# A change to a kernel

A Trainium2 kernel in Tile. Each change is traced through the code before it is run; then its result is given, and at the end why.

## The inputs

From the reference program:

~~~python
kernel_name = 'mk_adaln_attn_ffn_d1_seqx_r4_c226a1'
~~~

The reference program's inputs, by name, type and shape:

~~~text
x: float32 [8, 512, 256]
cond_1024: float32 [8, 256]
L0_cond_gate_w: float32 [768, 4]
L0_cond_gate_b: float32 [4]
L0_cond_time_w: float32 [256, 8]
L0_cond_time_b: float32 [8]
L0_cond_ew1: float32 [4, 256, 1024]
L0_cond_eb1: float32 [4, 1024]
L0_cond_ew2: float32 [4, 1024, 256]
L0_cond_eb2: float32 [4, 256]
L0_cond_sw1: float32 [256, 1024]
L0_cond_sb1: float32 [1024]
L0_cond_sw2: float32 [1024, 256]
L0_cond_sb2: float32 [256]
L0_attn_Wq: float32 [256, 512]
L0_attn_Wk: float32 [256, 512]
L0_attn_Wv: float32 [256, 512]
L0_attn_betas: float32 [1, 8, 1, 64]
L0_attn_Wo: float32 [512, 256]
L0_cond2_w_q: float32 [256, 256]
L0_cond2_b_q: float32 [256]
L0_cond2_w_k: float32 [256, 256]
L0_cond2_b_k: float32 [256]
L0_cond2_w_v: float32 [256, 256]
L0_cond2_b_v: float32 [256]
L0_cond2_w_o: float32 [256, 256]
L0_cond2_b_o: float32 [256]
L0_cond2_w_f1: float32 [256, 1024]
L0_cond2_b_f1: float32 [1024]
L0_cond2_w_f2: float32 [1024, 256]
L0_cond2_b_f2: float32 [256]
L0_cond2_w_ada: float32 [256, 1536]
L0_cond2_b_ada: float32 [1536]
L0_ffn_wqkv: float32 [2, 256, 1536]
L0_ffn_q_scale: float32 [2, 64]
L0_ffn_k_scale: float32 [2, 64]
L0_ffn_wo: float32 [2, 512, 256]
L0_ffn_ln_g: float32 [2, 256]
L0_ffn_ln_b: float32 [2, 256]
L0_ffn_w1: float32 [2, 256, 1364]
L0_ffn_b1: float32 [2, 1364]
L0_ffn_w2: float32 [2, 682, 256]
L0_ffn_b2: float32 [2, 256]
~~~

## The kernel

This version passes the check below. Parts that the changes do not touch are left out, as marked.

~~~python
import math
from contextlib import ExitStack
import numpy as np
import concourse.bass as bass
import concourse.tile as tile
from concourse import mybir
from concourse.masks import make_identity
from concourse._compat import with_exitstack
F32 = mybir.dt.float32
BF16 = mybir.dt.bfloat16
AF = mybir.ActivationFunctionType
ALU = mybir.AluOpType
AX = mybir.AxisListType
PSUM = bass.MemoryType.PSUM
P = 128
NB, SEQ, DIM = 8, 512, 256
NT = SEQ // P
NE, HID = 4, 1024
TOPK = 2
NFC = HID // P
HEAD, WRIST = SEQ // 3, 2 * (SEQ // 3)
AH, ADK, NSEG = 8, 64, 8
CH, CHD = 16, 16
LH, LDK = 8, 64
GHID = int(DIM * 4 * 2 / 3)
# ... lines 26 to 29 left out
BETA_RATIO = _beta(CHD / 2, 0.5) / _beta(DIM / 2, 0.5)
EPS = 1e-7
MAX_TANH = float(np.float32(1.0 - 1e-5))
MAX_LEN = math.atanh(MAX_TANH)
E_ROW = 4 * HID + NFC
C_BF1 = 0
C_LAYER = C_BF1 + NFC
LAYER_COLS = 4 + 2 * NGC
N_COLS = C_LAYER + 2 * LAYER_COLS
class Core:
    def __init__(self, tc):
        self.tc, self.nc = tc, tc.nc
    def mm(self, out, lhsT, rhs, start=True, stop=True):
        self.nc.tensor.matmul(out, lhsT=lhsT, rhs=rhs, start=start, stop=stop)
    def tr(self, out, in_):
        n = in_.shape[0]
        self.nc.tensor.transpose(out, in_, self.ident[:n, :n])
HOLD = "hold"
def pipeline(tasks):
    tasks, live, hold = iter(tasks), [], False
    while True:
        if not hold:
            live += [t for t in [next(tasks, None)] if t is not None]
        if not live:
            return
        said = [(t, next(t, StopIteration)) for t in live]
        live = [t for t, r in said if r is not StopIteration]
        hold = any(r is HOLD for _, r in said)
# ... lines 58 to 65 stand in the diff
    make_identity(nc, k.ident)
    nc.vector.memset(k.ones, 1.0)
    nc.vector.memset(k.mhalf, -0.5)
    k.cols = pool.tile([P, N_COLS], F32, name="cols")
def load_x(k, A):
    for b in range(NB):
        eng = k.nc.sync if b % 2 == 0 else k.nc.scalar
        eng.dma_start(
            out=k.X[:, b * NT : (b + 1) * NT, :],
            in_=A["x"][b].rearrange("(t p) d -> p t d", p=P),
# ... lines 76 to 82 stand in the diff
    with tc.tile_pool(name="c0", bufs=1, side="right") as p, tc.tile_pool(
        name="c0ps", bufs=1, space=PSUM
    ) as ps:
        cond = p.tile([NB, DIM], F32, name="cond")
        gsum = p.tile([P, NT, 3], F32, name="gsum")
        gw = p.tile([P, 3, 2, NE], F32, name="gw")
# ... lines 89 to 94 stand in the diff
            (gsum, "cst_gsum"),
            (gw, "gate_w"),
            (tw, "time_w"),
            (rows, "rows0"),
# ... lines 99 to 101 left out
        ):
            nc.gpsimd.dma_start(out=t, in_=A[n])
        sil = p.tile([NB, DIM], F32, name="sil")
        nc.scalar.activation(sil, cond, AF.Silu)
        cT_ps = ps.tile([P, 2, 2, NB], F32, name="cT_ps")
        for kc in range(2):
            k.tr(cT_ps[:, 0, kc, :], cond[:, kc * P : (kc + 1) * P])
            k.tr(cT_ps[:, 1, kc, :], sil[:, kc * P : (kc + 1) * P])
        cT = p.tile([P, 2, 2, NB], F32, name="cT")
        nc.vector.tensor_copy(cT, cT_ps)
        for i in range(3):
            ada_ps = ps.tile([NB, 2 * DIM], F32, name="ada_ps", tag="ada", bufs=2)
            sl = slice(i * 2 * DIM, (i + 1) * 2 * DIM)
# ... lines 115 to 124 stand in the diff
                for t in range(NT):
                    k.mm(
                        agg_ps[:, kc, b, :],
                        k.X[:, b * NT + t, kc * P : (kc + 1) * P],
# ... lines 129 to 134 left out
        mod_ps = ps.tile([NB, 3 * NE], F32, name="mod_ps")
        for i in range(6):
            k.mm(mod_ps[:, :NE], agg[:, i % 2, i // 2, :], gw[:, i // 2, i % 2, :], i == 0, False)
        k.mm(mod_ps[:, :NE], k.ones[:1, :NB], rows[:, :NE], False, True)
        for kc in range(2):
            k.mm(mod_ps[:, NE:], cT[:, 1, kc, :], tw[:, kc, :], kc == 0, False)
        k.mm(mod_ps[:, NE:], k.ones[:1, :NB], rows[:, NE : 3 * NE], False, True)
# ... lines 142 to 144 left out
        nc.vector.scalar_tensor_tensor(
            lg, mod[:, NE : 2 * NE], 1.0, mod[:, :NE], ALU.add, ALU.mult
# ... lines 147 to 150 left out
        sc = p.tile([NB, NE], F32, name="sc")
        nc.scalar.activation(sc, lg, AF.Exp, bias=st[:, 0:1])
# ... lines 153 to 203 left out
def mixture(k, A, wS, pw, eb2, mask5):
    nc, tc = k.nc, k.tc
    with tc.tile_pool(name="a", bufs=2, side="right") as p, tc.tile_pool(
        name="aps", bufs=1, space=PSUM
    ) as ps:
        ones = p.tile([P, SEQ], F32, name="ones_row", bufs=1)
# ... lines 210 to 229 left out
                tp = ps.tile([P, SEQ], F32, tag="tp", name="tp", bufs=1)
# ... lines 231 to 236 left out
            py = [ps.tile([P, SEQ], F32, tag="py", name="py", bufs=4) for _ in range(2)]
# ... lines 238 to 272 left out
def memory_attention(k, wB, betas):
# ... lines 274 to 279 left out
    with tc.tile_pool(name="b", bufs=2) as p, tc.tile_pool(
        name="bps", bufs=2, space=PSUM
    ) as ps:
        gate = p.tile([P, 2, AH * ADK], F32, name="gate", bufs=1)
# ... lines 284 to 296 left out
        T = {}
        def big(name):
            return ps.tile([P, 1024], F32, tag="big", name=name, bufs=3)
        def small(name):
            return ps.tile([P, 512], F32, tag="small", name=name, bufs=2)
# ... lines 302 to 306 left out
        def project(b):
            qT = p.tile([P, np_, SEQ], F32, tag="qT", name="qT", bufs=1)
            kT = p.tile([P, np_, SEQ], F32, tag="kT", name="kT", bufs=1)
# ... lines 310 to 314 left out
            def flip(pair, skT):
                tp = small("skt")
                for t in range(NT):
                    k.tr(tp[:, t * P : (t + 1) * P], skT[:, t * P : (t + 1) * P])
                nc.scalar.copy(
                    sk[:, :, pair * P : (pair + 1) * P], tp.rearrange("p (t f) -> p t f", t=NT)
                )
            for pair in range(np_):
                f = slice(pair * P, (pair + 1) * P)
                for w, dst in ((wk, kT), (wq, qT)):
                    pp = small("proj")
# ... lines 326 to 336 left out
            for t in range(NT):
                pp = small("projv")
                for kc in range(2):
                    k.mm(pp, xT[:, kc, t * P : (t + 1) * P], wv[:, kc, :], kc == 0, kc == 1)
                v2 = pp.rearrange("p (a h d) -> p a h d", a=np_, h=2)
# ... lines 342 to 369 left out
        def attend(b, t):
            qT, kT, sqT = T[b]
            sc = big("sc").rearrange("p (h q) -> p h q", h=2)[:, :, : np_ * 64]
            sc = sc.rearrange("p h (a j) -> p h a j", a=np_)
# ... lines 374 to 416 left out
            nc.scalar.copy(prT[:, :4], tp[:, :4])
            nc.scalar.copy(prT[:, 4:], tp[:, 4:])
            yield
            dot = big("dot").rearrange("p (h j) -> p h j", h=AH)
            for h in range(AH):
                k.mm(dot[:, h, :65], prT[:, h, :], v1[b % 2][:, t, h, :])
# ... lines 423 to 425 left out
            nc.vector.tensor_mul(
                d, dot[:, :, :64], rl.unsqueeze(2).to_broadcast([P, AH, 64])
# ... lines 428 to 433 left out
            for c in range(4):
                k.tr(tp[:, c * P : (c + 1) * P], att[:, c * P : (c + 1) * P])
            nc.vector.tensor_copy(attT, tp.rearrange("p (c t) -> p c t", c=4))
            yield
            o = small("o")[:, :DIM]
            for c in range(4):
# ... lines 440 to 445 stand in the diff
                for t in range(NT):
                    yield attend(b, t)
        pipeline(tasks())
def rsqrt(nc, x, y, t):
    bits = lambda a: a.bitcast(mybir.dt.int32)
    nc.vector.tensor_scalar(bits(y), bits(x), -0.5, float(0x5F3759DF), ALU.mult, ALU.add)
    for _ in range(3):
        nc.vector.tensor_mul(t, x, y)
# ... lines 454 to 464 stand in the diff
        nc.vector.tensor_scalar_max(c, n2, EPS * EPS)
        if w <= NT:
            nc.gpsimd.tensor_tensor(r, c, self.k.mhalf.to_broadcast([P, w]), ALU.pow)
        else:
            rsqrt(nc, c, r, self.new(w, f"{tag}t"))
        return c, r
    def length(self, n2, tag):
        c, r = self.inverse(n2, tag)
# ... lines 473 to 481 stand in the diff
        n, r = self.length(n2, "lg")
        y, y2, a, b, m, s = (self.new(w, f"log{i}") for i in range(6))
        nc.vector.tensor_scalar_min(y, n, MAX_TANH)
        nc.scalar.activation(a, y, AF.Ln, bias=1.0, scale=1.0)
        nc.scalar.activation(b, y, AF.Ln, bias=1.0, scale=-1.0)
        nc.vector.tensor_sub(a, a, b)
        nc.vector.tensor_mul(y2, y, y)
        nc.vector.tensor_scalar(s, y2, 1.0 / 11, 1.0 / 9, ALU.mult, ALU.add)
        for d in (7, 5, 3, 1):
            nc.vector.tensor_mul(s, s, y2)
            nc.vector.tensor_scalar_add(s, s, 1.0 / d)
        nc.vector.tensor_mul(s, s, y)
        nc.vector.tensor_scalar(m, y, 0.2, None, ALU.is_lt)
        nc.vector.scalar_tensor_tensor(s, a, -0.5, s, ALU.mult, ALU.add)
        nc.vector.tensor_mul(s, s, m)
        nc.vector.scalar_tensor_tensor(s, a, 0.5, s, ALU.mult, ALU.add)
        nc.vector.tensor_mul(s, s, r)
        return s
def hyperbolic(k, wC, rows):
    nc, tc = k.nc, k.tc
    D = DIM
    wqkv = wC[:, : 6 * D].rearrange("p (c f) -> p c f", c=2)
    wo = wC[:, 6 * D : 8 * D].rearrange("p (c f) -> p c f", c=2)
    w1 = wC[:, 8 * D : 16 * D].rearrange("p (c f) -> p c f", c=2)
    w2 = wC[:, 16 * D :].rearrange("p (c f) -> p c f", c=NFC)
    b_qkv, b_o, b_f2 = rows[:, : 3 * D], rows[:, 3 * D : 4 * D], rows[:, 4 * D :]
    nq = CH // 4
# ... lines 509 to 542 stand in the diff
            g = nm.log(x2)
            a = nm.new(NT, "ln_a")
            r = nm.new(NT, "ln_r")
            nc.vector.tensor_mul(a, g, g)
            nc.vector.tensor_mul(a, a, var)
# ... lines 548 to 554 stand in the diff
                    v[:, t, :], xs[t], mean[:, t : t + 1], r[:, t : t + 1], ALU.subtract, ALU.mult
                )
# ... lines 557 to 566 stand in the diff
                tp = gen("flip")
# ... lines 568 to 584 stand in the diff
            nc.vector.tensor_mul(n3, n3, a2)
            n, r = nm.length(n3, "j_l")
            nc.scalar.activation(s, n, AF.Tanh)
            nc.vector.tensor_mul(s, s, r)
            nc.vector.tensor_mul(s, s, f)
            nc.vector.tensor_mul(n3, s, s)
            nc.vector.tensor_mul(n3, n3, a2)
            nc.vector.tensor_mul(xa, xa, s)
            nc.vector.tensor_scalar(e, xa, 2.0, 1.0, ALU.mult, ALU.add)
            nc.vector.tensor_scalar(cb, x2, -1.0, 1.0, ALU.mult, ALU.add)
            nc.vector.tensor_mul(cb, cb, s)
            nc.vector.tensor_mul(s, x2, n3)
            nc.vector.tensor_add(s, s, e)
            nc.vector.tensor_scalar_max(s, s, EPS)
            nc.vector.reciprocal(s, s)
# ... lines 600 to 623 stand in the diff
                    pp = gen("qkv")[:, : hi - lo]
                    for kc in range(2):
                        k.mm(pp, vT[:, kc, t * P : (t + 1) * P], wqkv[:, kc, lo:hi], kc == 0, kc == 1)
# ... lines 627 to 681 stand in the diff
                    )
# ... lines 683 to 703 stand in the diff
                        s = ps.tile([P, 2, SEQ], F32, tag="s", name="s", bufs=2)
# ... lines 705 to 734 stand in the diff
            nc.vector.reduce_sum(o2, h2.rearrange("p (t h) -> p t h", h=CH), AX.X)
# ... lines 736 to 764 stand in the diff
                for kc in range(2):
                    k.mm(pp, w1[:, kc, fc * P : (fc + 1) * P], vT[:, kc, :], kc == 0, kc == 1)
# ... lines 767 to 816 stand in the diff
    I, D = LH * LDK, DIM
    tail = GHID - (NGC - 1) * P
    with tc.tile_pool(name="d", bufs=1) as p, tc.tile_pool(
        name="dsm", bufs=2
    ) as sm, tc.tile_pool(name="dps", bufs=1, space=PSUM) as ps:
        win32 = p.tile([P, 2 * P], F32, tag="scl", name="win32")
        nc.gpsimd.dma_start(out=win32, in_=A["cst_win"])
# ... lines 824 to 827 left out
        nc.vector.tensor_copy(identb, k.ident)
        W, S = {}, {}
        def big(name):
            return ps.tile([P, 1024], F32, tag="big", name=name, bufs=3)
        def small(name):
            return ps.tile([P, 512], F32, tag="small", name=name, bufs=2)
        def load_attention(l):
            wqkv = p.tile([P, 2, 3 * I], F32, tag="wqkv", name="wqkv")
            nc.sync.dma_start(out=wqkv, in_=A["w_qkv"][l].rearrange("p (c f) -> p c f", c=2))
            wo = p.tile([P, 4, D], F32, tag="wo", name="wo", bufs=2)
            nc.scalar.dma_start(
                out=wo, in_=A["w_d"][l][:, : 4 * D].rearrange("p (c f) -> p c f", c=4)
            )
            rot = p.tile([P, NT, 4 * LDK], F32, tag="rot", name="rot")
            nc.gpsimd.dma_start(out=rot, in_=A["cst_rot"].rearrange("p t a b d -> p t (a b d)"))
            scl = p.tile([P, 4 * LDK], F32, tag="scl", name="scl")
            nc.gpsimd.dma_start(out=scl, in_=A["qk_scale"][l].to_broadcast([P, 4 * LDK]))
# ... lines 845 to 848 left out
        def load_ffn(l):
            w = p.tile([P, 4 * GHID + NGC * D], F32, tag="w12", name="w12")
            nc.sync.dma_start(out=w, in_=A["w_d"][l][:, 4 * D :])
            b2 = p.tile([P, D], F32, tag="b2", name="b2", bufs=2)
            nc.scalar.dma_start(out=b2, in_=A["rows_d"][l].to_broadcast([P, D]))
# ... lines 854 to 856 left out
        def project(l, b):
            wqkv, rot = W["qkv", l], W["rot", l]
            hT = p.tile([P, 2, SEQ + 1], F32, tag="hT", name="hT")
            nc.gpsimd.memset(hT[:, 1, 0:1], 0.0)
            for kc in range(2):
                tp = small("hTp")
# ... lines 863 to 869 stand in the diff
            qkT = p.tile([P, 2 * np_, SEQ], F32, tag="qkT", name="qkT")
            v = p.tile([P, NT, I], F32, tag="v", name="v", bufs=2)
            S[l, b] = qkT, v
            todo = []
            def flip(t, qk):
                tp = big("qkTp").rearrange("p (c t) -> p c t", c=2 * np_)
                for c in range(2 * np_):
                    k.tr(tp[:, c, :], qk[:, c * P : (c + 1) * P])
                nc.scalar.copy(qkT[:, :np_, t * P : (t + 1) * P], tp[:, :np_])
                nc.vector.tensor_copy(qkT[:, np_:, t * P : (t + 1) * P], tp[:, np_:])
            def tmp(name):
                return p.tile([P, 2 * I], F32, tag="tmp", name=name, bufs=3)
            heads = lambda a: a.rearrange("p (s h d) -> p s h d", s=2, h=LH)
            for t in range(NT):
                pp = big("qk")
                pv = small("v")
                for i, o in enumerate((pp[:, :I], pp[:, I:], pv)):
                    for kc in range(2):
                        k.mm(
# ... lines 889 to 897 left out
                sq = tmp("sq")
# ... lines 899 to 929 left out
        def attend(l, b, t):
            qkT, v = S[l, b]
# ... lines 932 to 937 left out
            for half in range(2):
                sc = big("sc").rearrange("p (h a j) -> p h a j", h=2, a=2)[:, :, :, : nw * P]
# ... lines 940 to 959 left out
                for a in range(2):
                    pair = 2 * half + a
                    for h in range(2):
                        nc.scalar.activation(
# ... lines 964 to 966 left out
                            bias=nmx[:, pair, h : h + 1],
                            accum_out=l_sum[:, pair, h : h + 1],
# ... lines 969 to 972 left out
            for half in range(nw):
# ... lines 974 to 976 left out
                dst = prT[:, half * LH : (half + 1) * LH]
                nc.vector.tensor_copy(dst[:, :4], tp[:, :4])
                nc.scalar.copy(dst[:, 4:], tp[:, 4:])
            rl = sm.tile([P, LH], F32, tag="rl", name="rl")
# ... lines 981 to 983 left out
            for h in range(LH):
                for w in range(nw):
                    k.mm(
# ... lines 987 to 993 left out
            nc.vector.tensor_mul(o, po, rl.unsqueeze(2).to_broadcast([P, LH, LDK]))
# ... lines 995 to 997 left out
            oT = p.tile([P, 4, P], F32, tag="oT", name="oT")
            for c in range(4):
                k.tr(tp[:, c * P : (c + 1) * P], o[:, c * P : (c + 1) * P])
            nc.vector.tensor_copy(oT, tp.rearrange("p (c t) -> p c t", c=4))
            yield
# ... lines 1003 to 1017 stand in the diff
            bn = sm.tile([P, NT, 2, 6], F32, tag="bn", name="bn")
            mv = sm.tile([P, NT, 2], F32, tag="mv", name="mv")
            for t in range(NT):
                nc.vector.bn_stats(bn[:, t, 0, :], y[:, t, :P])
                nc.vector.bn_stats(bn[:, t, 1, :], h[:, t, P:])
                nc.vector.bn_aggr(mv[:, t, :], bn[:, t])
            rs = sm.tile([P, 2, NT], F32, tag="rs", name="rs")
            nc.vector.tensor_scalar_add(rs[:, 0, :], mv[:, :, 1], 1e-5)
            nc.gpsimd.tensor_tensor(
                rs[:, 1, :], rs[:, 0, :], k.mhalf.to_broadcast([P, NT]), ALU.pow
            )
            for t in range(NT):
                for o, i in ((h[:, t, :P], y[:, t, :P]), (h[:, t, P:], h[:, t, P:])):
                    nc.vector.tensor_scalar(
                        o, i, mv[:, t, 0:1], rs[:, 1, t : t + 1], ALU.subtract, ALU.mult
# ... lines 1033 to 1035 left out
            for kc in range(2):
                tp = small("hnTp")
                for t in range(NT):
                    k.tr(tp[:, t * P : (t + 1) * P], h[:, t, kc * P : (kc + 1) * P])
# ... lines 1040 to 1044 left out
            for c in range(NGC):
                n = P if c < NGC - 1 else tail
                pp = big("ag")
                for i in range(2):
                    lo = i * GHID + c * P
                    for kc in range(2):
                        k.mm(
                            pp[:n, i * SEQ : (i + 1) * SEQ],
                            w1[:, kc, lo : lo + n],
# ... lines 1054 to 1058 left out
                nc.scalar.activation(
                    gl[:n], pp[:n, SEQ:], AF.Gelu, bias=cols(4 + NGC + c, n)
                )
                nc.vector.scalar_tensor_tensor(
                    g[:n, c, :], pp[:n, :SEQ], cols(4 + c, n), gl[:n], ALU.add, ALU.mult
# ... lines 1064 to 1066 left out
            for t in range(NT):
                pp = small("w2")[:, :D]
                for c in range(NGC):
                    n = P if c < NGC - 1 else tail
                    k.mm(
                        pp, g[:n, c, t * P : (t + 1) * P], w2[:n, c, :], c == 0, c == NGC - 1
                    )
# ... lines 1074 to 1083 stand in the diff
                load_ffn(1)
        def tasks():
            last = None
            for l in range(2):
# ... lines 1088 to 1094 left out
            yield iter((HOLD,) * 4)
            yield ffn(*last)
        load_attention(0)
        load_ffn(0)
        pipeline(tasks())
@with_exitstack
# ... lines 1101 to 1109 stand in the diff
                eb2 = pa.tile([NE + 1, DIM], F32, name="eb2")
                mask5 = pa.tile([NE + 1, SEQ], F32, name="mask5")
                for i, (lo, hi) in enumerate(((0, 2 * HID), (2 * HID, E_ROW))):
                    eng = nc.scalar if i % 2 else nc.sync
                    eng.dma_start(out=wS[:, lo:hi], in_=A["w_s"][:, lo:hi])
                conditioning(k, A, gate)
                nc.gpsimd.dma_start(out=eb2, in_=A["eb2"])
                nc.gpsimd.dma_start(out=mask5, in_=A["cst_mask5"])
                wB = pb.tile([P, 4096], F32, name="wB")
                betas = pb.tile([P, AH * ADK], F32, name="betas")
                nc.sync.dma_start(out=wB, in_=A["w_b"])
# ... lines 1121 to 1135 stand in the diff
    c = -(-r // P)
    out = np.zeros((c * P, n), w.dtype)
    out[:r] = w
    return out.reshape(c, P, n).transpose(1, 0, 2).reshape(P, c * n)
def _col(v):
    return _rows(v[:, None])
def _shape_constants():
    f32 = np.float32
    c = {}
    tok = np.arange(SEQ)
    hp = (tok < HEAD) | (tok >= WRIST)
    wp = tok >= HEAD
    g = np.stack([np.full(SEQ, 1 / SEQ), hp / hp.sum(), wp / wp.sum()], -1).astype(f32)
    c["cst_gsum"] = g.reshape(NT, P, 3).transpose(1, 0, 2)
    m = np.ones((NE + 1, SEQ), f32)
# ... lines 1151 to 1159 left out
    sc = ((half + 0.4 * LDK) / (1.4 * LDK)) ** ((t - SEQ // 2) / (P // 2))
# ... lines 1161 to 1221 left out
def kernel(**inputs):
# ... lines 1223 to 1225 left out
    arrays, A = {}, {}
    for n, a in _pack({n: np.asarray(v) for n, v in inputs.items()}).items():
        arrays[f"in_{n}_dram"] = a
        A[n] = nc.dram_tensor(
# ... lines 1230 to 1236 left out
~~~

## The check

Each version is built for the chip and then run in the instruction-level simulator with its race detector on. The run must end, and the outputs must be finite and agree with the reference within bounds. A version can fail by a data race, a semaphore race, a deadlock, NaN or inf, wrong values, a read of memory that it has not written, or a refusal by the build. The simulator fills memory that was never written with NaN and refuses most reads of bytes that still belong to an earlier tile. Tile gives a tile its slot at its first write; tiles of one tag take their slots in the order in which the code first writes them, while other ready work may be reordered; a deadlock over slots is found when the kernel is built. The race detector takes semaphore waits and drains, with what follows from them, as order. Queue order serves between TensorE's matmuls and transposes, except in the row-tile case below; on another engine it does not order a compute instruction's write after an earlier compute instruction's read, whatever the distance. It also counts as data races, when nothing orders them, two engines on one PSUM bank and 32-partition quadrant, reads included; two matmuls from different row tiles of one tiling mode into one bank and quadrant; and two Pool instructions in which different Q7 cores both read or both write the same 16 partitions, the cores being counted from each operand's start partition. A wait on an engine's compute instruction covers its earlier compute instructions. Most reads of SBUF or PSUM bytes last written under another tensor's name are refused, padding included.

## Change 1, to the kernel above

~~~diff
--- before.py
+++ after.py
@@ -58,8 +58,6 @@
 def persistent(k, pool):
     nc = k.nc
     k.X = pool.tile([P, NB * NT, DIM], F32, name="X")
-    k.Y = pool.tile([P, NB * NT, DIM], F32, name="Y")
-    k.ccT = k.Y.rearrange("p t d -> p (t d)").rearrange("p (b c n) -> p b c n", b=NB, c=2)
     k.ident = pool.tile([P, P], F32, name="ident")
     k.ones = pool.tile([NB, P], F32, name="ones")
     k.mhalf = pool.tile([P, 1], F32, name="mhalf")
@@ -76,7 +74,6 @@
         )
 def conditioning(k, A, gate):
     nc, tc = k.nc, k.tc
-    k.ada8 = gate.tile([NB, 6 * DIM], F32, name="ada8")
     k.pick = gate.tile([P, NB, TOPK, 4], F32, name="pick")
     k.erow = gate.tile([P, NB, TOPK], mybir.dt.int32, name="erow")
     k.w5T = gate.tile([NE + 1, NB], F32, name="w5T")
@@ -89,6 +86,7 @@
         tw = p.tile([P, 2, 2 * NE], F32, name="tw")
         rows = p.tile([1, 3 * NE + 6 * DIM], F32, name="rows0")
         wada = p.tile([P, 2, 6 * DIM], F32, name="wada")
+        ada8 = p.tile([NB, 6 * DIM], F32, name="ada8")
         num = p.tile([P, NE + 1], F32, name="num")
         for t, n in (
             (cond, "cond"),
@@ -115,10 +113,11 @@
             for kc in range(2):
                 k.mm(ada_ps, cT[:, 0, kc, :], wada[:, kc, sl], kc == 0, False)
             k.mm(ada_ps, k.ones[:1, :NB], rows[:, 3 * NE :][:, sl], False, True)
-            nc.vector.tensor_copy(k.ada8[:, sl], ada_ps)
+            nc.vector.tensor_copy(ada8[:, sl], ada_ps)
         for c in (1, 4):
             sl = slice(c * DIM, (c + 1) * DIM)
-            nc.vector.tensor_scalar_add(k.ada8[:, sl], k.ada8[:, sl], 1.0)
+            nc.vector.tensor_scalar_add(ada8[:, sl], ada8[:, sl], 1.0)
+        nc.sync.dma_start(out=k.ada, in_=ada8)
         agg_ps = ps.tile([P, 2, NB, 3], F32, name="agg_ps")
         for b in range(NB):
             for kc in range(2):
@@ -440,6 +439,7 @@
                 k.mm(o, attT[:, c, :], wo[:, c, :], c == 0, c == 3)
             x = k.X[:, b * NT + t, :]
             nc.vector.tensor_add(x, x, o)
+            nc.sync.dma_start(out=k.x1[b, t * P : (t + 1) * P, :], in_=x)
         def tasks():
             for b in range(NB):
                 yield project(b)
@@ -454,11 +454,11 @@
         nc.vector.scalar_tensor_tensor(t, t, -0.5, y, ALU.mult, ALU.mult)
         nc.vector.scalar_tensor_tensor(y, t, 1.5, y, ALU.add, ALU.mult)
 class Norms:
-    def __init__(self, k, pool):
-        self.k, self.pool = k, pool
+    def __init__(self, k, pool, name):
+        self.k, self.pool, self.name = k, pool, name
     def new(self, n, tag):
-        bufs = 1 if n > NT * CH else 2
-        return self.pool.tile([P, n], F32, tag=f"{tag}{n}", name=tag, bufs=bufs)
+        bufs = 1 if n > 3 * NT else 2
+        return self.pool.tile([P, n], F32, tag=f"{self.name}_{tag}{n}", name=tag, bufs=bufs)
     def inverse(self, n2, tag):
         nc, w = self.k.nc, n2.shape[1]
         c, r = self.new(w, f"{tag}c"), self.new(w, f"{tag}r")
@@ -473,9 +473,9 @@
         n = self.new(n2.shape[1], f"{tag}n")
         self.k.nc.vector.tensor_mul(n, c, r)
         return n, r
-    def shorten(self, n2, tag="sh"):
+    def shorten(self, n2, by=1.0, tag="sh"):
         _, r = self.inverse(n2, tag)
-        self.k.nc.vector.tensor_scalar(r, r, MAX_LEN, 1.0, ALU.mult, ALU.min)
+        self.k.nc.vector.tensor_scalar(r, r, MAX_LEN * by, by, ALU.mult, ALU.min)
         return r
     def log(self, n2):
         nc, w = self.k.nc, n2.shape[1]
@@ -509,34 +509,38 @@
     with tc.tile_pool(name="c", bufs=1, side="right") as p, tc.tile_pool(
         name="csm", bufs=2, side="right"
     ) as sm, tc.tile_pool(name="cps", bufs=1, space=PSUM) as ps:
-        nm = Norms(k, sm)
-        qk_tok = p.tile([P, 2, CH, 32], F32, name="qk_tok")
-        v_aug = p.tile([P, NT, CH, 32], F32, name="v_aug")
-        nc.gpsimd.memset(qk_tok, 0.0)
-        nc.gpsimd.memset(v_aug, 0.0)
-        nc.gpsimd.memset(v_aug[:, :, :, CHD : CHD + 1], 1.0)
+        qk_tok = [p.tile([P, 2, NT, 4, 32], F32, name=f"qk_tok{i}") for i in range(2)]
+        v_aug = [p.tile([P, NT, 4, 32], F32, name=f"v_aug{i}") for i in range(4)]
+        for i, t in enumerate(v_aug):
+            nc.gpsimd.memset(t, 0.0)
+            nc.gpsimd.memset(t[:, :, :, CHD : CHD + 1], 1.0)
+            if i < 2:
+                nc.vector.memset(qk_tok[i], 0.0)
         ones = p.tile([P, 1], F32, name="ones_col")
         nc.gpsimd.memset(ones, 1.0)
-        S = {}
+        S, Q = {}, {}
+        norms = {n: Norms(k, sm, n) for n in ("b", "m", "e")}
         def gen(name):
-            return ps.tile([P, 512], F32, tag="gen", name=name, bufs=2)
+            return ps.tile([P, 512], F32, tag="gen", name=name, bufs=3)
         def ada_rows(b, lo, n, tag):
-            hot = sm.tile([NB, P], F32, tag="hot", name="hot")
-            nc.vector.tensor_scalar_mul(hot, k.ones, k.ident[:NB, b : b + 1])
             out = p.tile([P, n, D], F32, tag=tag, name=tag)
-            for i in range(0, n, 2):
-                pp = gen("adab")
-                k.mm(pp, hot, k.ada8[:, (lo + i) * D : (lo + i + 2) * D])
-                nc.scalar.copy(out[:, i : i + 2, :], pp.rearrange("p (c d) -> p c d", c=2))
+            nc.sync.dma_start(
+                out=out.rearrange("p n d -> p (n d)"),
+                in_=k.ada[b : b + 1, lo * D : (lo + n) * D].to_broadcast([P, n * D]),
+            )
             return out
-        def modulated(xs, sh, sc):
-            bn = sm.tile([P, NT, 6], F32, tag="bn", name="bn")
-            mv = sm.tile([P, NT, 2], F32, tag="mv", name="mv")
+        def square_sum(src, out):
+            junk = p.tile([P, D], F32, tag="junk", name="junk", bufs=2)
+            nc.scalar.activation(junk, src, AF.Square, accum_out=out)
+        def modulated(nm, xs, sh, sc, v):
+            bn, mv = nm.new(NT * 6, "bn"), nm.new(NT * 2, "mv")
+            bn = bn.rearrange("p (t c) -> p t c", t=NT)
+            mv = mv.rearrange("p (t c) -> p t c", t=NT)
             for t in range(NT):
                 nc.vector.bn_stats(bn[:, t, :], xs[t])
                 nc.vector.bn_aggr(mv[:, t, :], bn[:, t, :])
             mean, var = mv[:, :, 0], mv[:, :, 1]
-            x2 = sm.tile([P, NT], F32, tag="x2", name="x2", bufs=4)
+            x2 = sm.tile([P, NT], F32, tag=f"{nm.name}_x2", name="x2", bufs=4)
             nc.vector.tensor_mul(x2, mean, mean)
             nc.vector.tensor_add(x2, x2, var)
             nc.vector.tensor_scalar_mul(x2, x2, float(D))
@@ -548,7 +552,7 @@
             nc.vector.tensor_scalar_add(a, a, 1e-6)
             nc.gpsimd.tensor_tensor(r, a, k.mhalf.to_broadcast([P, NT]), ALU.pow)
             nc.vector.tensor_mul(r, r, g)
-            v = p.tile([P, NT, D], F32, tag="v", name="v")
+            yield
             v2 = nm.new(NT, "v2")
             for t in range(NT):
                 nc.vector.tensor_scalar(
@@ -557,10 +561,9 @@
                 nc.gpsimd.tensor_mul(v[:, t, :], v[:, t, :], sc)
                 nc.gpsimd.tensor_add(v[:, t, :], v[:, t, :], sh)
                 square_sum(v[:, t, :], v2[:, t : t + 1])
-            return v, v2, x2
-        def square_sum(src, out):
-            junk = p.tile([P, D], F32, tag="junk", name="junk", bufs=2)
-            nc.scalar.activation(junk, src, AF.Square, accum_out=out)
+                if t % 2:
+                    yield
+            return v2, x2
         def flip(src, tag):
             out = p.tile([P, 2, SEQ], F32, tag=tag, name=tag)
             for kc in range(2):
@@ -568,17 +571,19 @@
                 for t in range(NT):
                     k.tr(tp[:, t * P : (t + 1) * P], src[:, t, kc * P : (kc + 1) * P])
                 nc.vector.tensor_copy(out[:, kc, :], tp)
+                yield
             return out
-        def joined(xs, x2, u, gate, ys):
-            u2, a2, xa = (nm.new(NT, f"j_{i}") for i in ("u2", "a2", "xa"))
-            for t in range(NT):
-                square_sum(u[:, t, :], u2[:, t : t + 1])
-                nc.gpsimd.tensor_mul(u[:, t, :], u[:, t, :], gate)
-                square_sum(u[:, t, :], a2[:, t : t + 1])
-                junk = p.tile([P, D], F32, tag="junkv", name="junkv")
-                nc.vector.tensor_mul(junk, u[:, t, :], xs[t])
-                nc.vector.reduce_sum(xa[:, t : t + 1], junk, AX.X)
-            yield
+        def sums(nm, t, xs, u, gate, acc):
+            u2, a2, xa = acc
+            square_sum(u[:, t, :], u2[:, t : t + 1])
+            nc.gpsimd.tensor_mul(u[:, t, :], u[:, t, :], gate)
+            square_sum(u[:, t, :], a2[:, t : t + 1])
+            junk = p.tile([P, D], F32, tag="junkv", name="junkv")
+            nc.vector.scalar_tensor_tensor(
+                junk, u[:, t, :], 1.0, xs[t], ALU.mult, ALU.mult, accum_out=xa[:, t : t + 1]
+            )
+        def joined(nm, xs, x2, u, acc):
+            u2, a2, xa = acc
             f = nm.shorten(u2)
             n3, s, e, cb = (nm.new(NT, f"j_{i}") for i in ("n3", "s", "e", "cb"))
             nc.vector.tensor_mul(n3, f, f)
@@ -600,24 +605,28 @@
             nc.vector.tensor_mul(cb, cb, s)
             nc.vector.tensor_add(e, e, n3)
             nc.vector.tensor_mul(e, e, s)
-            for t in range(NT):
-                nc.vector.tensor_scalar_mul(ys[t], xs[t], e[:, t : t + 1])
+            yield
+            for t in range(NT):
+                nc.scalar.activation(xs[t], xs[t], AF.Copy, scale=e[:, t : t + 1])
                 nc.vector.scalar_tensor_tensor(
-                    ys[t], u[:, t, :], cb[:, t : t + 1], ys[t], ALU.mult, ALU.add
-                )
+                    xs[t], u[:, t, :], cb[:, t : t + 1], xs[t], ALU.mult, ALU.add
+                )
+                if t % 2:
+                    yield
         def head_sums(src, out):
             sq = p.tile([P, src.shape[1]], F32, tag="sq", name="sq")
             nc.scalar.activation(sq, src, AF.Square)
             nc.vector.reduce_sum(out, sq.rearrange("p (h d) -> p h d", d=CHD), AX.X)
-        def before(b):
-            xs = [k.X[:, b * NT + t, :] for t in range(NT)]
+        def tiles(b):
+            return [k.X[:, b * NT + t, :] for t in range(NT)]
+        def begin(b):
+            nm = norms["b"]
             rows = ada_rows(b, 0, 2, "ada_a")
-            v, v2, x2 = modulated(xs, rows[:, 0, :], rows[:, 1, :])
-            yield
-            vT = flip(v, "vT")
+            v = p.tile([P, NT, D], F32, tag="v_b", name="v")
+            v2, x2 = yield from modulated(nm, tiles(b), rows[:, 0, :], rows[:, 1, :], v)
             f = nm.shorten(v2)
-            yield
-            u = p.tile([P, NT, 3 * D], F32, tag="wide", name="u")
+            vT = yield from flip(v, "vT_b")
+            u = p.tile([P, NT, 3 * D], F32, tag="u_b", name="u", bufs=2)
             h2 = nm.new(NT * 48, "h2")
             for t in range(NT):
                 for lo, hi in ((0, 512), (512, 768)):
@@ -627,55 +636,53 @@
                     nc.vector.scalar_tensor_tensor(
                         u[:, t, lo:hi], pp, f[:, t : t + 1], b_qkv[:, lo:hi], ALU.mult, ALU.add
                     )
+                    yield
                 head_sums(u[:, t, :], h2[:, t * 48 : (t + 1) * 48])
-                yield
             u2 = nm.new(NT * 3, "u2")
             nc.vector.reduce_sum(u2, h2.rearrange("p (s h) -> p s h", h=CH), AX.X)
-            cf = nm.new(NT * 3, "cf")
-            nc.vector.tensor_scalar_mul(cf, nm.shorten(u2), BETA_RATIO)
+            cf = nm.shorten(u2, BETA_RATIO)
             c2 = nm.new(NT * 3, "c2")
             nc.vector.tensor_mul(c2, cf, cf)
             h3 = h2.rearrange("p (s h) -> p s h", h=CH)
             wide = lambda a: a.unsqueeze(2).to_broadcast([P, NT * 3, CH])
             nc.vector.tensor_mul(h3, h3, wide(c2))
+            yield
             fh = nm.shorten(h2)
             fh3 = fh.rearrange("p (s h) -> p s h", h=CH)
             nc.vector.tensor_mul(fh3, fh3, wide(cf))
             S[b] = dict(u=u, fh=fh, x2=x2)
-        def heads(b):
-            u, fh = S[b]["u"], S[b]["fh"]
-            qT = p.tile([P, nq, SEQ], F32, tag="qT", name="qT")
-            kT = p.tile([P, nq, SEQ], F32, tag="kT", name="kT")
-            for t in range(NT):
-                for i, eng in enumerate((nc.vector, nc.gpsimd, nc.gpsimd)):
-                    dst = (qk_tok[:, 0], qk_tok[:, 1], v_aug[:, t])[i]
-                    fac = fh[:, t * 48 + i * CH : t * 48 + (i + 1) * CH]
-                    eng.tensor_mul(
-                        dst[:, :, :CHD],
-                        u[:, t, i * D : (i + 1) * D].rearrange("p (h d) -> p h d", d=CHD),
-                        fac.unsqueeze(2).to_broadcast([P, CH, CHD]),
-                    )
-                for i, dst in enumerate((qT, kT)):
-                    tp = gen("qkT")
-                    for a in range(nq):
-                        k.tr(
-                            tp[:, a * P : (a + 1) * P],
-                            qk_tok[:, i, 4 * a : 4 * a + 4, :].rearrange("p h d -> p (h d)"),
-                        )
-                    nc.scalar.copy(
-                        dst[:, :, t * P : (t + 1) * P], tp.rearrange("p (a t) -> p a t", a=nq)
-                    )
-            S[b].update(qT=qT, kT=kT)
-        def attention(b):
-            qT, kT = S[b]["qT"], S[b]["kT"]
-            o = p.tile([P, NT, D], F32, tag="o", name="o", bufs=2)
-            S[b]["o"] = o
+            yield
+        def heads(g):
+            b, a = divmod(g, nq)
+            u = S[b]["u"].rearrange("p t (i h d) -> p i t h d", i=3, d=CHD)
+            fac = S[b]["fh"].rearrange("p (t i h) -> p i t h", t=NT, i=3)
+            hs = slice(4 * a, 4 * a + 4)
+            tok, aug = qk_tok[g % 2], v_aug[g % 4]
+            Q[g] = []
+            for i, eng in enumerate((nc.vector, nc.gpsimd, nc.gpsimd)):
+                dst = aug if i == 2 else tok[:, i]
+                eng.tensor_mul(
+                    dst[:, :, :, :CHD],
+                    u[:, i, :, hs, :],
+                    fac[:, i, :, hs].unsqueeze(3).to_broadcast([P, NT, 4, CHD]),
+                )
+            for i, name in enumerate(("qT", "kT")):
+                tp = gen("qkT")
+                for t in range(NT):
+                    k.tr(
+                        tp[:, t * P : (t + 1) * P],
+                        tok[:, i, t, :, :].rearrange("p h d -> p (h d)"),
+                    )
+                dst = p.tile([P, SEQ], F32, tag=name, name=name, bufs=4)
+                nc.scalar.copy(dst, tp)
+                Q[g].append(dst)
+        def attention():
             pend, done = [], []
-            def values(a, jt, pts, oT):
+            def values(g, jt, pts, oT):
                 for h in range(4):
                     k.mm(
                         oT[32 * h : 32 * h + 32, :],
-                        v_aug[:, jt, 4 * a + h, :],
+                        v_aug[g % 4][:, jt, h, :],
                         pts[h // 2][:, h % 2, :],
                         jt == 0,
                         jt == NT - 1,
@@ -683,21 +690,26 @@
                 if jt == NT - 1:
                     oS = p.tile([P, SEQ], F32, tag="oS", name="oS", bufs=2)
                     nc.vector.tensor_copy(oS, oT)
-                    done.append((a, oS))
-            def finish(a, oS):
+                    done.append((g, oS))
+            def finish(g, oS):
+                b, a = divmod(g, nq)
                 tp = gen("oTok")
                 for t in range(NT):
                     k.tr(tp[:, t * P : (t + 1) * P], oS[:, t * P : (t + 1) * P])
                 tp = tp.rearrange("p (t h d) -> p t h d", t=NT, h=4)
                 rl = sm.tile([P, NT, 4], F32, tag="rl", name="rl")
                 nc.vector.reciprocal(rl, tp[:, :, :, CHD])
+                o = S[b]["o"][:, :, 4 * a * CHD : 4 * (a + 1) * CHD]
                 nc.vector.tensor_mul(
-                    o[:, :, 4 * a * CHD : 4 * (a + 1) * CHD].rearrange("p t (h d) -> p t h d", h=4),
+                    o.rearrange("p t (h d) -> p t h d", h=4),
                     tp[:, :, :, :CHD],
                     rl.unsqueeze(3).to_broadcast([P, NT, 4, CHD]),
                 )
-            for a in range(nq):
-                oT = ps.tile([P, SEQ], F32, tag="oT", name="oT", bufs=2)
+            for g in range(NB * nq):
+                if g % nq == 0:
+                    S[g // nq]["o"] = p.tile([P, NT, D], F32, tag="o", name="o", bufs=2)
+                qT, kT = Q[g]
+                oT = ps.tile([P, SEQ], F32, tag="oT", name="oT")
                 for jt in range(NT):
                     pts = []
                     for half in range(2):
@@ -705,30 +717,28 @@
                         for i in range(2):
                             h = 2 * half + i
                             r = slice(32 * h, 32 * h + CHD)
-                            k.mm(s[:, i, :], kT[r, a, jt * P : (jt + 1) * P], qT[r, a, :])
+                            k.mm(s[:, i, :], kT[r, jt * P : (jt + 1) * P], qT[r, :])
                         pt = p.tile([P, 2, SEQ], F32, tag="pt", name="pt", bufs=3)
                         nc.scalar.activation(pt, s, AF.Exp, scale=1.0 / math.sqrt(CHD))
                         pts.append(pt)
-                    pend.append((a, jt, pts, oT))
+                    pend.append((g, jt, pts, oT))
                     if len(pend) > 1:
                         values(*pend.pop(0))
                     if jt == 1 and done:
                         finish(*done.pop(0))
                     yield
-            for v in pend:
-                values(*v)
-            yield
+            values(*pend.pop(0))
             finish(*done.pop(0))
-        def after(b):
-            o, x2 = S[b]["o"], S[b]["x2"]
-            xs = [k.X[:, b * NT + t, :] for t in range(NT)]
-            ys = [k.Y[:, b * NT + t, :] for t in range(NT)]
-            rows = ada_rows(b, 2, 4, "ada_b")
+            yield
+        def middle(b):
+            nm, o, x2, xs = norms["m"], S[b]["o"], S[b]["x2"], tiles(b)
+            gate = ada_rows(b, 2, 1, "ada_m")[:, 0, :]
             h2 = nm.new(NT * CH, "oh2")
             for t in range(NT):
                 head_sums(o[:, t, :], h2[:, t * CH : (t + 1) * CH])
-            w = nm.new(NT * CH, "ow")
-            nc.vector.tensor_scalar_mul(w, nm.shorten(h2), 1.0 / BETA_RATIO)
+                if t % 2:
+                    yield
+            w = nm.shorten(h2, 1.0 / BETA_RATIO)
             nc.vector.tensor_mul(h2, h2, w)
             nc.vector.tensor_mul(h2, h2, w)
             o2 = nm.new(NT, "o2")
@@ -736,29 +746,34 @@
             f = nm.shorten(o2)
             w3 = w.rearrange("p (t h) -> p t h", h=CH)
             nc.vector.tensor_mul(w3, w3, f.unsqueeze(2).to_broadcast([P, NT, CH]))
-            o3 = o.rearrange("p t (h d) -> p (t h) d", d=CHD)
-            nc.gpsimd.tensor_mul(o3, o3, w.unsqueeze(2).to_broadcast([P, NT * CH, CHD]))
-            yield
-            oT = flip(o, "vT")
-            yield
-            u = p.tile([P, NT, D], F32, tag="u_out", name="u_out")
+            for i in range(2):
+                ts = slice(2 * i, 2 * i + 2)
+                o3 = o[:, ts, :].rearrange("p t (h d) -> p (t h) d", d=CHD)
+                w2c = w[:, 2 * i * CH : 2 * (i + 1) * CH]
+                eng = nc.gpsimd if i else nc.vector
+                eng.tensor_mul(o3, o3, w2c.unsqueeze(2).to_broadcast([P, 2 * CH, CHD]))
+            yield
+            oT = yield from flip(o, "vT_m")
+            acc = [nm.new(NT, f"j_{i}") for i in ("u2", "a2", "xa")]
             for t in range(NT):
                 pp = gen("wo")[:, :D]
                 for kc in range(2):
                     k.mm(pp, oT[:, kc, t * P : (t + 1) * P], wo[:, kc, :], kc == 0, kc == 1)
-                nc.vector.tensor_add(u[:, t, :], pp, b_o)
-                if t % 2:
-                    yield
-            yield from joined(xs, x2, u, rows[:, 0, :], ys)
-            yield
-            v, v2, x2 = modulated(ys, rows[:, 1, :], rows[:, 2, :])
+                nc.vector.tensor_add(o[:, t, :], pp, b_o)
+                sums(nm, t, xs, o, gate, acc)
+                yield
+            yield from joined(nm, xs, x2, o, acc)
+        def end(b):
+            nm, xs = norms["e"], tiles(b)
+            rows = ada_rows(b, 3, 3, "ada_e")
+            v = p.tile([P, NT, D], F32, tag="v_e", name="v")
+            v2, x2 = yield from modulated(nm, xs, rows[:, 0, :], rows[:, 1, :], v)
             f = nm.shorten(v2)
             for t in range(NT):
-                nc.vector.tensor_scalar_mul(v[:, t, :], v[:, t, :], f[:, t : t + 1])
-            yield
-            vT = flip(v, "vT")
-            yield
-            uT = p.tile([P, NFC, SEQ], F32, tag="wide", name="uT")
+                nc.scalar.activation(v[:, t, :], v[:, t, :], AF.Copy, scale=f[:, t : t + 1])
+            yield
+            vT = yield from flip(v, "vT_e")
+            uT = p.tile([P, NFC, SEQ], F32, tag="uT", name="uT")
             sq = p.tile([P, SEQ], F32, tag="sqs", name="sqs")
             for fc in range(NFC):
                 pp = gen("f1")
@@ -767,50 +782,57 @@
                 bias = k.cols[:, C_BF1 + fc : C_BF1 + fc + 1]
                 nc.vector.tensor_scalar(uT[:, fc, :], pp, bias, None, ALU.add)
                 if fc == 0:
-                    nc.scalar.activation(sq, uT[:, fc, :], AF.Square)
+                    nc.scalar.activation(sq, pp, AF.Square, bias=bias)
                 else:
-                    s = p.tile([P, SEQ], F32, tag="sq1", name="sq1")
-                    nc.scalar.activation(s, uT[:, fc, :], AF.Square)
+                    s = p.tile([P, SEQ], F32, tag="sq1", name="sq1", bufs=2)
+                    nc.scalar.activation(s, pp, AF.Square, bias=bias)
                     nc.gpsimd.tensor_add(sq, sq, s)
-                if fc % 2:
-                    yield
+                yield
             n_ps = gen("u_len")[:, :NT]
             for t in range(NT):
                 k.mm(n_ps[:, t : t + 1], sq[:, t * P : (t + 1) * P], ones)
             n2 = nm.new(NT, "f1_2")
             nc.vector.tensor_copy(n2, n_ps)
             f = nm.shorten(n2)
-            yield
-            u = p.tile([P, NT, D], F32, tag="u_out", name="u_out")
+            acc = [nm.new(NT, f"j_{i}") for i in ("u2", "a2", "xa")]
             for t in range(NT):
                 pp = gen("f2")[:, :D]
                 for fc in range(NFC):
                     k.mm(pp, uT[:, fc, t * P : (t + 1) * P], w2[:, fc, :], fc == 0, fc == NFC - 1)
                 nc.vector.scalar_tensor_tensor(
-                    u[:, t, :], pp, f[:, t : t + 1], b_f2, ALU.mult, ALU.add
-                )
+                    v[:, t, :], pp, f[:, t : t + 1], b_f2, ALU.mult, ALU.add
+                )
+                sums(nm, t, xs, v, rows[:, 2, :], acc)
                 yield
-            yield from joined(ys, x2, u, rows[:, 3, :], ys)
+            yield from joined(nm, xs, x2, v, acc)
+        def after(b):
+            yield from middle(b)
+            yield from end(b)
         def drain(g):
             for _ in g:
                 pass
-        drain(before(0))
-        heads(0)
-        for b in range(NB):
-            def filler():
-                if b:
-                    yield from after(b - 1)
-                    yield
-                if b + 1 < NB:
-                    yield from before(b + 1)
-            fill = filler()
-            for _ in attention(b):
-                next(fill, None)
-                next(fill, None)
-            drain(fill)
-            if b + 1 < NB:
-                heads(b + 1)
-        drain(after(NB - 1))
+        n = 4 * nq
+        steps = attention()
+        begun = [begin(b) for b in range(NB)]
+        drain(begun[0])
+        for g in range(2):
+            heads(g)
+        live = []
+        for i in range(NB * n + 1):
+            next(steps)
+            if i % 4 == 3 and i // 4 + 2 < NB * nq:
+                g = i // 4 + 2
+                drain(begun[g // nq])
+                heads(g)
+            b = (i + 6) // n + 1
+            if b < NB and (i == 0 or (i + 6) % n == 0):
+                live.append(begun[b])
+            if i >= n and (i - n) % n == 2:
+                live.append(after(i // n - 1))
+            live = [f for f in live if next(f, HOLD) is not HOLD]
+        live.append(after(NB - 1))
+        while live:
+            live = [f for f in live if next(f, HOLD) is not HOLD]
 def windowed(k, A, out):
     nc, tc = k.nc, k.tc
     np_ = LH // 2
@@ -863,7 +885,7 @@
                 for t in range(NT):
                     k.tr(
                         tp[:, t * P : (t + 1) * P],
-                        k.Y[:, b * NT + t, kc * P : (kc + 1) * P],
+                        k.X[:, b * NT + t, kc * P : (kc + 1) * P],
                     )
                 nc.vector.tensor_copy(hT[:, kc, kc : kc + SEQ], tp)
             yield HOLD
@@ -1003,15 +1025,18 @@
             pp = small("wo")[:, :D]
             for c in range(4):
                 k.mm(pp, oT[:, c, :], wo[:, c, :], c == 0, c == 3)
-            y = k.Y[:, b * NT + t, :]
+            y = k.X[:, b * NT + t, :]
             nc.vector.tensor_add(y, y, pp)
         def ffn(l, b):
             w1, w2, b2 = W["w1", l], W["w2", l], W["b2", l]
             col = C_LAYER + l * LAYER_COLS
             cols = lambda i, n=P: k.cols[:n, col + i : col + i + 1]
-            y = k.Y[:, b * NT : (b + 1) * NT, :]
+            y = k.X[:, b * NT : (b + 1) * NT, :]
             h = p.tile([P, NT, D], F32, tag="h", name="h")
             nc.vector.memset(h[0:1, 0, P:], 0.0)
+            if l == 1:
+                x1 = p.tile([P, NT, D], F32, tag="x1", name="x1", bufs=2)
+                nc.gpsimd.dma_start(out=x1, in_=k.x1[b].rearrange("(t p) d -> p t d", p=P))
             nc.sync.dma_start(out=h[1:, :, P:], in_=y[: P - 1, :, P:])
             nc.sync.dma_start(out=h[0:1, 1:, P:], in_=y[P - 1 :, : NT - 1, P:])
             yield
@@ -1074,10 +1099,9 @@
                 nc.vector.tensor_add(y[:, t, :], y[:, t, :], pp)
                 nc.gpsimd.tensor_add(y[:, t, :], y[:, t, :], b2)
                 if l == 1:
-                    x = k.X[:, b * NT + t, :]
-                    nc.gpsimd.tensor_add(x, x, y[:, t, :])
+                    nc.gpsimd.tensor_add(y[:, t, :], y[:, t, :], x1[:, t, :])
                     eng = nc.sync if t % 2 else nc.scalar
-                    eng.dma_start(out=out[b, t * P : (t + 1) * P, :], in_=x)
+                    eng.dma_start(out=out[b, t * P : (t + 1) * P, :], in_=y[:, t, :])
                 if t % 2:
                     yield
             if l == 0 and b == NB - 1:
@@ -1101,9 +1125,13 @@
 def stack_kernel(ctx: ExitStack, tc: tile.TileContext, A, out: bass.AP):
     nc = tc.nc
     k = Core(tc)
+    dram = ctx.enter_context(tc.tile_pool(name="dram", bufs=1, space=bass.MemoryType.DRAM))
+    k.ada = dram.tile([NB, 6 * DIM], F32, name="ada")
+    k.x1 = dram.tile([NB, SEQ, DIM], F32, name="x1d")
     persistent(k, ctx.enter_context(tc.tile_pool(name="keep", bufs=1)))
     load_x(k, A)
-    with tc.tile_pool(name="gate", bufs=1) as gate:
+    with tc.tile_pool(name="gate", bufs=1) as gate, tc.tile_pool(name="cc", bufs=1) as cc:
+        k.ccT = cc.tile([P, NB, 2, SEQ], F32, name="ccT")
         with tc.tile_pool(name="wb", bufs=1) as pb:
             with tc.tile_pool(name="wa", bufs=1, side="right") as pa:
                 wS = pa.tile([P, E_ROW], F32, name="wS")
@@ -1121,15 +1149,15 @@
                 nc.gpsimd.dma_start(out=betas, in_=A["betas"].to_broadcast([P, AH * ADK]))
                 mixture(k, A, wS, pa, eb2, mask5)
             memory_attention(k, wB, betas)
-        with tc.tile_pool(name="wc", bufs=1) as pc:
-            wC = pc.tile([P, 24 * DIM], F32, name="wC")
-            rows = pc.tile([P, 5 * DIM], F32, name="rows_c")
-            nc.gpsimd.dma_start(out=rows, in_=A["rows_c"].to_broadcast([P, 5 * DIM]))
-            for i, (lo, hi) in enumerate(((0, 6), (6, 8), (8, 16), (16, 24))):
-                eng = nc.scalar if i % 2 else nc.sync
-                sl = slice(lo * DIM, hi * DIM)
-                eng.dma_start(out=wC[:, sl], in_=A["w_c"][:, sl])
-            hyperbolic(k, wC, rows)
+    with tc.tile_pool(name="wc", bufs=1) as pc:
+        wC = pc.tile([P, 24 * DIM], F32, name="wC")
+        rows = pc.tile([P, 5 * DIM], F32, name="rows_c")
+        nc.gpsimd.dma_start(out=rows, in_=A["rows_c"].to_broadcast([P, 5 * DIM]))
+        for i, (lo, hi) in enumerate(((0, 6), (6, 8), (8, 16), (16, 24))):
+            eng = nc.scalar if i % 2 else nc.sync
+            sl = slice(lo * DIM, hi * DIM)
+            eng.dma_start(out=wC[:, sl], in_=A["w_c"][:, sl])
+        hyperbolic(k, wC, rows)
     windowed(k, A, out)
 def _rows(w):
     r, n = w.shape
~~~

### Trace

**Step 1. The hunks in order.**
- `persistent`: `k.Y` and the `k.ccT` view go. `ccT` becomes its own tile in pool `cc`.
- `conditioning`: `ada8` is now local and is stored by DMA to the DRAM tile `k.ada`.
- `memory_attention`: each `x` tile is also stored to `k.x1`.
- `Norms`: tags get a name prefix, the `bufs` threshold becomes 12 columns, and `shorten` takes `by`.
- `hyperbolic` setup: two `qk_tok`, four `v_aug`, `gen` with 3 bufs, `ada_rows` by broadcast DMA.
- `modulated`, `flip`, `sums`, `joined` are now generators or split, with more yields, and results go into `xs` in place.
- `before/heads/attention/after` become `begin`, `heads(g)`, one long `attention()`, `middle`, `end`, with a new driver loop and tail loop.
- `windowed`: `Y` becomes `X`, and `x1` is reloaded by DMA for layer 1.
- `stack_kernel`: DRAM pool, `cc` pool, and `wc` moved outside `gate`.

**Step 2. DRAM tiles.** Does anything read `k.ada` before it is written? `nc.sync.dma_start(out=k.ada, in_=ada8)` fills all 8 × 1536 values in `conditioning`, after the three copies and the two `+1.0` ops on slices 1 and 4. `k.x1[b, ...]` is stored for every `(b, t)` in `attend`, then read per `b` in `ffn`. Both are pool tiles, so the dependencies are tracked. The later in-place writes to `X` in `joined` wait for the store's read of `x`. Closed.

**Step 3. PSUM in `hyperbolic`.** `gen` takes 3 banks, `s` is 4 KiB × 2 = 4 banks, and `oT` takes 1. The sum is 8 of 8. With one `oT`, is the next one first written too early? `values(g-1, 3)` pops at step `4g` and copies to `oS`, while `values(g, 0)` comes at step `4g+1`. That order holds.

**Step 4. SBUF in `hyperbolic`.** Outside the working pools: X 32768, ident 512, ones 512, cols 160, mhalf 32, wC 24576, rows 5120, giving 63680. Pool `c`, in KiB: qk_tok 8, v_aug 8, ada 2+1+3, junk 2, junkv 1, v_b 4, three vT 12, u_b 24, sq 3, qT 8, kT 8, pt 12, oS 4, o 8, v_e 4, uT 16, sqs 2, sq1 4. That is 134 KiB = 137216 bytes, plus about 32 for `ones_col`. Pool `csm`: four 192-wide tags 3072, four 64-wide 1024, about 114 small slots at 32 bytes 3648, and the 12-wide, bn, mv and rl tiles about 1100, near 8850 in all. The total is about 209780 against about 212800. It fits, narrowly, if small tiles pad to 32 bytes.

**Step 5. Operands.** `scalar_tensor_tensor` with `accum_out` has SBUF inputs. `AF.Square` reads PSUM `pp` on ScalarE, and GpSimd touches SBUF only. `shorten` gives `min(r*MAX_LEN*by, by)`, which is `by` times the old value for positive `by`. Nothing illegal.

**Step 6. `begin` against `heads`.** `fh` is 192 wide, so it has one slot. `begin` has 15 yields: 3 in `modulated`, 2 in `flip`, 8 in the projection, 2 at the end. `fh` is first written in the 15th `next`. `begun[1]` starts at i=0 and is drained at i=11, after `heads(3)` at i=7. `begun[2]` starts at i=10 and its 15th `next` is at i=24, while `heads(7)` runs at i=23. The old `fh` is read before the new one is written. `u_b` has 2 slots: `u(2)` is first written at i=15, and `u(0)` is last read at i=7. The four `x2` slots and two `o` slots also suffice: `middle(0)` ends by i=30, `o(2)` is first written at i=37, and `x2(4)` at i=42.

**Step 7. `heads` against `attention`.** `heads(g)` runs at i=4(g-2)+3 and attention on `g` starts at i=4g. Four `qT`/`kT` slots hold the three live groups. `v_aug[g % 4]` was last used by group g-4. `finish(4b+3)` comes at i=16b+17, and `after(b)` starts at i=16b+18. Closed.

**Step 8. `after` against the next `after`.** `middle` has 12 yields: 2, 1, 2 (`flip`), 4, 3 (`joined`). `end` has 21: y1–y3 `modulated`, y4, y5–y6 `flip`, y7–y14 `fc`, y15–y18 the `f2` loop, y19–y21 `joined`. So `end(b)` takes its k-th `next` at i=16b+29+k, and it needs ticks 30 to 50 for b=0. `end(1)` begins at i=46, so the two overlap. The tags `v_e` and `ada_e` have one slot each.

Question: does that overlap lock in the steady state? At i=46 `end(0)` runs `f2` t=2, then `end(1)` asks for `ada_e`, held by `end(0)` until t=3. At i=47 `end(0)` runs t=3 first (its #18), whose `sums` writes `junk` tiles. After it `end(1)` #2 writes `v_e` for the first time and must wait for `joined` of `end(0)` at #20 and #21, later in the code. Its `square_sum(v[:, t, :], ...)` takes a `junk` tile that waits too. But #19 to #21 of `end(0)` use no `junk`, no `gen` and no `v_e` of batch 1. Other ready work may pass, so `v_e(0)` is freed. The steady state survives, by a single tick.

**Step 9. The tail.** The loop runs i=0..128. `after(6)` is appended at i=114, so `end(6)` #k falls on tick 125+k. `live.append(after(NB - 1))` follows i=128 directly, so `after(7)` gets its first `next` at tick 129, not 130, which the period of 16 would give. `end(7)` #1 is then tick 141 and #2 is tick 142.

- Tick 142: `end(6)` #17 is `f2` t=2. Then `end(7)` #2 runs `nc.vector.tensor_scalar(v[:, t, :], xs[t], ...)`, the first write of `v_e(7)`, followed by `square_sum(v[:, t, :], v2[...])`, whose `junk` is first written by an activation reading `v_e(7)`.
- Tick 143: `end(6)` #18 is `f2` t=3. It writes `v[:, 3, :]` of `v_e(6)`, and `sums` calls `square_sum` twice on it, each with a new `junk` tile.

`v_e(7)` needs the only slot, held by `v_e(6)` until its t=3 sums and `joined` are done. Those sums need `junk` tiles that come after `end(7)`'s `junk` tiles in the code. Tiles of one tag are first written in code order, so they wait for `end(7)`'s. Those wait for `v_e(7)`. The ring is closed: `v_e(7)` → `v_e(6)` release → `junk` of t=3 → `junk` of `end(7)` → `v_e(7)`. The two `junk` slots do not help, because the order of first writes blocks and not the slot count.

**Step 10. Does anything break the ring?** `v_e` has `bufs` 1 from the pool, and `name="v"` adds none. The first write of `v_e(7)` cannot be dropped, and t=3 of `end(6)` cannot skip its `junk`. In `live`, `after(6)` stands before `after(7)`, but within tick 142 that gives only #17. `ada_e(7)`, requested at tick 141, waits for t=3 as well and adds a second path into the ring through the GpSimd multiply before `square_sum`.

**Step 11. Remaining places.** In `windowed`, `Y` → `X` is consistent, and `x1` holds the value from before the hyperbolic block, as the old `X` did.

**Step 12. Weighing.** The slot ring at ticks 142/143 holds on every schedule, and the build meets it before any simulation. The space sum is tight but appears to fit. The forecast is a deadlock over slots.

Verdict before the run: it deadlocks (chance of passing: 7 in 100).

### Result

The version deadlocked.

~~~text
DeadlockException: Deadlock detected!
Tile ada_e_13080 (needed by I-13081, InstDMACopy from kernel.py::527) is waiting for a slot of tag 'ada_e' (without tag= or offset=, a tile's tag is its name) of pool 'c' (bufs=1); all of that tag's slots are held by ada_e_12647.
Tile v_13082 (needed by I-13154, InstTensorScalarPtr from kernel.py::558) is waiting for a slot of tag 'v_e' of pool 'c' (bufs=1); all of that tag's slots are held by v_12649.
If the tiles on a line above must be live at the same time, raise bufs= for their tag or give some of them another tag.
  line 1261, in kernel: with tile.TileContext(nc) as tc:
~~~

## Trying a fix

Step 9 found it: `ada_e_13080` and `v_13082` are the requests of `end(7)`, and `ada_e_12647` and `v_12649` are the slots of `end(6)`. `live.append(after(NB - 1))` must come one round later, restoring the loop's period of 16, without more SBUF.

~~~diff
--- before.py
+++ after.py
@@ -831,4 +831,5 @@
                 live.append(after(i // n - 1))
             live = [f for f in live if next(f, HOLD) is not HOLD]
+        live = [f for f in live if next(f, HOLD) is not HOLD]
         live.append(after(NB - 1))
         while live:
~~~

The extra round advances `after(6)` alone, so `after(7)` starts at tick 130. At tick 143 `end(6)` #18 then writes its `junk` tiles before `end(7)` #2 writes `v_e`, as in the steady state. No tile or slot is added, so the SBUF total and the eight PSUM banks stay. The margin is still one tick. Races or wrong values that the build failure hid remain possible, but none appears in the printed lines. Chance of passing: 86 in 100.

The patched version passed the check.

The run confirms that one round more before `after(7)` removes the deadlock and that the scheduled program passes the check; it was not run on a chip. The patch cures the fault: the last pass takes the loop's spacing again. It gives up one round of overlap in the tail. The extra round, tick 129, does not advance `after(6)` alone, as the try says: `after(5)` is still live there and takes `end(5)` #20, and only `after(7)` is left out. The order of `end` against the next `end` still rests on one tick, in the loop as in the tail.

## Why change 1 failed

First writes within one tag follow code order, so a pass whose first write of a `junk` tile waits for a slot of another tag also holds back every first write of a `junk` tile that comes later in the code. The message prints the two waits for slots; the link through `junk` is read from the code. The rule is in the check's text. Before the change, each `filler` was drained before the next was made, and the last `after` was drained alone, so no two of these passes interleaved.

On a chip. The build stops while the instructions are being ordered, so no program exists and nothing reaches a chip.

The trace in hindsight. Steps 8 and 9 decided it, and both hold. `end(6)` takes its k-th `next` at tick 125+k, and `end(7)` at 140+k before the patch; the patched version makes that 141+k, which is the loop's own spacing. Recounted: `middle` 12 yields, `end` 21, `begin` 15, pool `c` 134 KiB, outside pools 63680 bytes; all agree. Step 4's fit rested on assumed 32-byte padding and an estimated count of small slots; the patched version keeps those tiles, and its pass settles that they fit.

To carry over. Where staggered generators share a tag whose slots can all be held and another tag such as `junk`, recount the offset between neighbours at the last, separately started pass as well as in the loop: one tick less can put the later pass's first write ahead of one the earlier pass still needs.
